# A change to a kernel

A Trainium2 kernel in raw Bass. Each change is traced through the code before it is run; then its result is given, and at the end why.

## The inputs

From the reference program:

~~~python
kernel_name = 'mk_macaron_d1_jaxref_r8_72c62c'
~~~

The reference program's inputs, by name, type and shape:

~~~text
L0_attn_x: float32 [4, 512, 256]
L0_attn_wq_codes: float32 [256, 2048]
L0_attn_wq_scales: float32 [8, 2048]
L0_attn_bq: float32 [2048]
L0_attn_wk_codes: float32 [256, 2048]
L0_attn_wk_scales: float32 [8, 2048]
L0_attn_bk: float32 [2048]
L0_attn_wv_codes: float32 [256, 2048]
L0_attn_wv_scales: float32 [8, 2048]
L0_attn_bv: float32 [2048]
L0_attn_wo_codes: float32 [2048, 256]
L0_attn_wo_scales: float32 [64, 256]
L0_attn_bo: float32 [256]
L0_ffn_router_w: float32 [16, 256]
L0_ffn_gate_w: float32 [16, 256, 128]
L0_ffn_up_w: float32 [16, 256, 128]
L0_ffn_down_w: float32 [16, 128, 256]
L0_ffn_shared_gate_w: float32 [256, 256]
L0_ffn_shared_up_w: float32 [256, 256]
L0_ffn_shared_down_w: float32 [256, 256]
~~~

## The kernel

This version passes the check below. Parts that the changes do not touch are left out, as marked.

~~~python
from contextlib import ExitStack
import concourse.bass as bass
from concourse import mybir
P = 128
F32 = mybir.dt.float32
F32R = mybir.dt.float32r
BF16 = mybir.dt.bfloat16
F16 = mybir.dt.float16
I32 = mybir.dt.int32
U32 = mybir.dt.uint32
ALU = mybir.AluOpType
ACT = mybir.ActivationFunctionType
# ... lines 13 to 16 left out
B, S, D = 4, 512, 256
NTOK = B * S
NT = NTOK // P
KT = D // P
H, HD = 16, 128
QB = S // P
NE, TOPK, FE, FS = 16, 2, 128, 256
HG = 4
NG = H // HG
UNITS = B * H
LN_EPS = 1e-5
ROOT_SEED = float(0x5F3759DF)
SM_SCALE = float(HD) ** -0.5
P_SCALE = 2.0 ** 15
RUNS = 3
SEG = RUNS * NE
REGION = NTOK + P
SPARE = NE * REGION
XROWS = SPARE + P
FILL = P * NE // P
NR = 48
NPAIR = NR // 2
W_SH = KT * 2 * FS + (FS // P) * D
W_EX = KT * 2 * FE + D
CH = W_EX
SH_CHUNKS = W_SH // CH
NCHUNK = SH_CHUNKS + NE
STAGES = 4
RESULTS = 3
EARLY = (1, 2)
FIRST_PRE = 3
SECOND_PRE = 9
PART = 2 * HD
PARTS_G = 4 * HG
C_ID, C_IOTA, C_S = 0, 128, 144
C_T = C_S + SEG + 1
C_FILL = C_T + 2
C_ROW = C_FILL + 2
WORDS = NR // 4
C_NEED = C_ROW + NPAIR + WORDS
C_N = C_NEED + NPAIR
GROUPS = (1, 3) + 5 * (4,)
FIRST_RUN = 4
assert ((QB - 1) * S * TOPK - NE * (P - 1)) / P > 2 * FIRST_RUN - 1
MOST = 20
assert ((QB - 1) * S * TOPK + NE * (P - 1)) // P <= 2 * MOST
# ... lines 63 to 68 stand in the diff
O_SMALL = O_Z + NE * 2 * W_EX
O_T1 = O_Z + 25600
R_WORDS = O_SMALL + 3072
Y_WORDS = NT * D
O_PM = Y_WORDS
O_RAW = O_PM + QB * S
WORK = O_RAW + 3 * CH
def wait(eng, sem, value):
    if value > 0:
        eng.wait_ge(sem, value)
class Carver:
    def __init__(self, tensor, start=0):
        self.t, self.at = tensor, start
    def cut(self, words):
        a = self.t[:, self.at:self.at + words]
        self.at += words
        return a
class Steps:
    def __init__(self, eng, sem):
        self.eng, self.sem, self.n = eng, sem, 0
    def did(self, ins):
        ins.then_inc(self.sem, 1)
        self.n += 1
    def settle(self):
        self.eng.wait_ge(self.sem, self.n)
    def link(self, ins):
        self.did(ins)
        self.settle()
class Views:
    pass
SEMAPHORES = (
    "cst_in rw_in rw tri b_in bo_in bo bias w_hi w_lo e_in dv av pool_steps "
    "pre_in pre_mul pre_out "
    "rstd0 rstda rstd1 ve0 vea ve1 lnact xn_act0 xn_acta xn_act1 xn_dve0 xn_dvea xn_dve1 xn_pool1 "
    "xt0 xta xt1 xt_hi0 xt_hia xt_hi1 xt_lo0 xt_loa xt_lo1 "
    "lg0 lg1 lg_sb rk_sb l_read0 l_read1 hot0 hot1 e2 rank0 rank1 cnt pos0 pos1 posp "
    "tt row behind need there blank fill0 gpos empty fill1 scat0 scat_3 toff0 toff1 "
    "gu silu h h_hi h_lo dn x_add "
    "r_xt r_xhi r_xlo r_gu r_silu r_h r_ht "
    "r_hhi r_hlo r_dn r_ev comb0 comb1 out "
    "wprep q k v s o y q_hi q_lo k_hi k_lo v_hi v_lo max exp sums rsum p_a p_b cast_pool o_hi o_lo y_add sh_out sh_in"
).split()
def build(nc, t):
    with ExitStack() as ctx:
        def sb(name, shape, dt=F32):
            return ctx.enter_context(nc.sbuf_tensor(name, shape, dt))
        m = Views()
        m.X = sb("X", [P, NT, D])
        with nc.sbuf_tensor("under_sh", [P, O_SH], F32), \
             nc.sbuf_tensor("turned0", [P, 2, 2, 2, QB, P], F16) as turned0, \
             nc.sbuf_tensor("under_1", [P, O_T1 - O_SH - QB * S], F32), \
             nc.sbuf_tensor("turned1", [P, 2, 2, 2, QB, P], F16) as turned1:
            m.turned = (turned0, turned1)
        R = sb("R", [P, R_WORDS], F32R)
        work = sb("work", [P, WORK])
        cst = sb("cst", [P, C_N])
        m.cst = cst
        m.ident = cst[:, C_ID:C_ID + P]
        m.iota = cst[:, C_IOTA:C_IOTA + NE]
        m.tri = sb("tri", [P, P], BF16)
        m.one = sb("one", [P, P], BF16)
        m.stats = sb("stats", [P, QB, 6])
        m.mv = sb("mv", [P, NT, 2])
        m.ln = sb("ln", [P, 2, 4, QB])
        m.rstd = sb("rstd", [P, 2, NT])
        m.rw = sb("rw", [P, KT, 2, NE], F32R)
        m.A = sb("A", [P, NT + 1, NE], BF16)
        m.hot = sb("hot", [P, 2, TOPK, QB, NE])
        m.lg = sb("lg", [P, QB, NE])
        m.top = sb("top", [P, QB, 8])
        m.idx = sb("idx", [P, QB, 8], U32)
        m.dl = sb("dl", [P, 3, NT])
        m.wt = sb("wt", [P, TOPK, NT])
        m.pos = sb("pos", [P, TOPK, NT], I32)
        tab = sb("tab", [P, 2 * SEG + 2 + NE + QB])
        runs = sb("runs", [P, QB * NE + 4 * SEG])
        m.tt = sb("tt", [P, 4])
        m.gpos = sb("gpos", [P, TOPK, NT], I32)
        m.fill = sb("fill", [P, 1], I32)
        m.toff = sb("toff", [1, NPAIR], I32)
        m.words = sb("words", [1, WORDS], I32)
        m.need = sb("need", [1, B * RESULTS], I32)
        m.bias = sb("bias", [P, 3, H])
        soft = sb("soft", [P, 3, QB])
        m.mx, m.sm, m.ri = (soft[:, i, :] for i in range(3))
        m.bank = [ctx.enter_context(nc.psum_tensor(f"bank{i}", [P, 512], F32)) for i in range(8)]
# ... lines 155 to 160 left out
        m.any_rows = [R[:, at:at + NT * D].bitcast(F32) for at in (O_XT, O_Z)]
# ... lines 162 to 169 left out
        c = Carver(R, O_Z)
        m.Wv = c.cut(2 * 2 * KT * HG * HD).rearrange("p (g l k n) -> p g l k n", g=2, l=2, k=KT)
        m.V = c.cut(2 * 2 * QB * HG * HD).rearrange("p (i l b n) -> p i l b n", i=2, l=2, b=QB)
        m.Wh = c.cut(HG * 3 * 2 * PART).rearrange("p (h a l n) -> p h a l n", h=HG, a=3, l=2)
        m.qT = c.cut(2 * S).rearrange("p (l n) -> p l n", l=2)
        m.kT = c.cut(2 * S).rearrange("p (l n) -> p l n", l=2)
        m.PT = c.cut(2 * QB * S).rearrange("p (l b n) -> p l b n", l=2, b=QB)
        m.oT = c.cut(2 * S).rearrange("p (l n) -> p l n", l=2)
        assert c.at == O_T1 and O_T1 + QB * S <= R_WORDS and QB * S <= 2 * W_SH
        Yw = work[:, 0:Y_WORDS]
        m.rows = Yw.rearrange("p (t d) -> p t d", t=NT)
        m.sg_later = m.rows[:, NT - 4:NT, :].rearrange("p (j i) d -> p j i d", j=2)
        m.yb = Yw[:, 0:TOPK * QB * D].rearrange("p (b k t d) -> p b k t d", b=1, k=TOPK, t=QB)
        m.xna = Yw[:, TOPK * QB * D:2 * TOPK * QB * D].rearrange("p (b t d) -> p b t d", b=2, t=QB)
        m.pre_raw = Yw[:, 0:2 * W_EX].rearrange("p (b n) -> p b n", b=2)
        m.pre_w = Yw[:, 2 * W_EX:4 * W_EX].rearrange("p (l n) -> p l n", l=2)
        m.bo = Yw[:, 4 * W_EX:4 * W_EX + D]
        Pw = work[:, O_PM:O_RAW]
        m.planes = Pw.bitcast(F16).rearrange("p (q l n) -> p q l n", q=QB, l=2)
        m.tri_one = Pw[:, 0:2 * P]
        m.rwT = Pw[:, 2 * P:2 * P + KT * NE].rearrange("p (k e) -> p k e", k=KT)
        c = Carver(runs)
        m.count = c.cut(QB * NE).rearrange("p (q e) -> p q e", q=QB)
        m.upto = c.cut(SEG).bitcast(I32).rearrange("p (r e) -> p r e", r=RUNS)
        m.length, m.cum, m.ahead = c.cut(SEG), c.cut(SEG), c.cut(SEG)
        c = Carver(tab)
        m.begin, m.shift, m.own, m.skipped = c.cut(SEG + 1), c.cut(SEG), c.cut(NE), c.cut(QB)
        assert CH <= 4 * D
        m.sg_first = Pw[:, 4 * D:4 * D + 2 * S].rearrange("p (j n) -> p j n", j=2)
        c = Carver(Pw)
        m.dnb = c.cut(RESULTS * 2 * D).rearrange("p (b n) -> p b n", b=RESULTS)
        m.hr = c.cut(4 * P).rearrange("p (b j n) -> p b j n", b=2, j=2)
        Rw = work[:, O_RAW:WORK]
        m.stg = [Rw[:, i * CH:(i + 1) * CH] for i in range(3)] + [Pw[:, 0:CH]]
        c = Carver(Rw, 3 * CH - 3 * QB * NE)
        m.lg_sb = c.cut(2 * QB * NE)
        m.rk_sb = c.cut(QB * NE)
        m.hT2 = m.xT[:, :, :, 0:S].rearrange("p l j n -> p j l n")
        m.raw = Rw[:, 0:2 * 4 * PART].rearrange("p (c b n) -> p c b n", c=2, b=4)
        s = {}
        def sem(name):
            s[name] = ctx.enter_context(nc.semaphore(name if len(name) > 2 else f"a_{name}"))
            return s[name]
        for name in SEMAPHORES:
            sem(name)
        m.x_in = [sem(f"x_in{i}") for i in range(QB)]
        m.staged = [sem(f"staged{i}") for i in range(STAGES)]
        m.xs_in = [sem(f"xs_in{i}") for i in range(NT // 2)]
        m.put = [sem(f"put{i}") for i in range(RESULTS)]
        m.y_first = [sem(f"y_first{i}") for i in range(B)]
        m.y_in = [sem(f"y_in{i}") for i in range(B)]
        m.raw_in = [sem(f"raw_in{i}") for i in range(4)]
        m.flipped = [sem(f"flip{h}") for h in range(2)]
        block = ctx.enter_context(nc.Block())
        @block.sync
        def _(sp):
            sync_program(nc, sp, t, m, s)
        @block.gpsimd
        def _(pool):
            pool_program(nc, pool, m, s)
        @block.scalar
        def _(act):
            act_program(nc, act, t, m, s)
        @block.vector
        def _(dve):
            dve_program(nc, dve, m, s)
        @block.tensor
        def _(pe):
            pe_program(nc, pe, m, s)
XS_F = 32 * (NR // NT)
PUT_F = 16 * (NPAIR // RESULTS)
STORE_AT = 11
PART_AT = {13: 0, 15: 1, 17: 2, 19: 3}
COUNT = (2 * QB * NE, 2 * QB * NE + NT * NE)
TABLE = (COUNT[1], COUNT[1] + NPAIR + WORDS)
def chunk_place(m, c):
    if c < SH_CHUNKS:
        return [m.Wsh[:, l, c * CH:(c + 1) * CH] for l in range(2)]
    return [m.We[:, c - SH_CHUNKS, l, :] for l in range(2)]
def shared_banks(f, step):
    if (f, step) == (1, 3):
        return 0, 4
    return (6, 0) if f == 0 and step < EARLY[0] else (0, 6)
def gate_bank(m, f, k):
    late = f == 1 and k >= 2 * EARLY[1]
    return m.bank[(2 if late else 4) + k % 2]
def shared_place(m, f, k):
    if k < 2 * EARLY[f]:
        return m.sg_first[:, k % 2].rearrange("p (i d) -> p i d", i=2)
    return m.sg_later[:, k % 2]
def turned_h(m, f, step):
    return m.hT2 if (f, step) in ((1, 1), (1, 2)) else m.hT
# ... lines 262 to 292 left out
def weight_work():
    work = {1: [("o", 0, 0)], 2: [("o", 0, 1)], 3: [("o", 0, 2)], 4: [("o", 0, 3)]}
    for g in range(1, NG):
        first = 16 * g
        for hh in range(HG):
            at = 4 + hh // 2 if g == 1 else first - 8 + hh // 2
            work.setdefault(at, []).append(("v", g, hh))
        for hh in range(HG):
            work.setdefault(first - HG + hh, []).extend([("q", g, hh), ("k", g, hh)])
        for hh in range(HG):
            work.setdefault(first + max(0, hh - 1), []).append(("o", g, hh))
# ... lines 304 to 312 left out
    return g * PARTS_G + {"v": hh, "q": HG + 2 * hh, "k": HG + 2 * hh + 1, "o": 3 * HG + hh}[kind]
def whole_block(m, u, l, kb):
    return m.turned[u % 2][:, :, :, l, kb, :]
def whole_into(m, l, kb):
    return m.PT[:, l, kb, :].rearrange("p (h q n) -> p h q n", h=2, q=2)
def sync_program(nc, sp, t, m, s):
    def x_load(q):
        sp.dma_start(m.X[:, QB * q:QB * q + QB, :], t["x"][q * S:(q + 1) * S, :]
                     .rearrange("(p t) d -> p t d", p=P)).then_inc(m.x_in[q], 16)
    def chunk(c):
        wait(sp, s["w_lo"], c - STAGES + 1)
        sp.dma_start(m.stg[c % STAGES], t["ffn_w"][:, c * CH:(c + 1) * CH]).then_inc(m.staged[c % STAGES], 16)
    x_load(0)
    x_load(1)
    sp.dma_start(m.cst[:], t["consts"]).then_inc(s["cst_in"], 16)
    sp.dma_start(m.rwT[:], t["router"].rearrange("p (k e) -> p k e", k=KT)).then_inc(s["rw_in"], 16)
    x_load(2)
    sp.dma_start(m.tri_one, t["tri_one"]).then_inc(s["cst_in"], 16)
    chunk(0)
    x_load(3)
    chunk(1)
    chunk(2)
    sp.dma_start(m.bias[:], t["attn_bias"].rearrange("p (a h) -> p a h", a=3)).then_inc(s["b_in"], 16)
    sp.dma_start(m.xs_dram[0][SPARE:XROWS, :], t["empty"][:, 0:D]).then_inc(s["empty"], 16)
    def empty_spare():
        sp.dma_start(m.xs_dram[1][SPARE:XROWS, :], t["empty"][:, 0:D]).then_inc(s["empty"], 16)
    def flip(u, half):
        sp.wait_ge(s["p_a"], QB * u + 2 * half + 2)
        sp.wait_ge(s["p_b"], QB * u + 2 * half + 2)
        wait(sp, s["cast_pool"], 8 * (u - 1))
        sp.dma_start_transpose(m.turned[u % 2][:, half].rearrange("p q l b n -> p (q l b) n"),
                               m.planes[:, 2 * half:2 * half + 2].rearrange("p q l n -> p (q l n)"))\
            .then_inc(m.flipped[half], 16)
    def store(f, p):
        sp.wait_ge(s["r_ev"], NPAIR * f + p + 1)
        if f == 0 and p == FIRST_RUN:
            sp.wait_ge(s["blank"], 16 * BLANKS)
        sp.dma_start(m.y_tiles[2 * p * P:(2 * p + 2) * P, :].rearrange("(j p) d -> p j d", p=P),
                     m.dnb[:, p % RESULTS].rearrange("p (j d) -> p j d", j=2)).then_inc(m.put[p % RESULTS], 16)
    def part(n):
        b = n % 4
        wait(sp, s["wprep"], n - 3)
        sp.dma_start(m.raw[:, :, b, :], t["parts"][n].rearrange("p (c n) -> p c n", c=2)).then_inc(m.raw_in[b], 16)
    def tile_loads(f):
        sp.wait_ge(s[f"toff{f}"], 1)
        sp.wait_ge(s["scat0"], 16 * TOPK * (NT - QB) * (f + 1))
        done = 0
        for group in GROUPS:
            if done == FIRST_RUN:
                sp.wait_ge(s["scat_3"], 16 * TOPK * QB * (f + 1))
                sp.wait_ge(s["empty"], 32 if f else 16)
                sp.wait_ge(s[f"fill{f}"], 16)
            _, words = nc.values_load_multi_w_load_instructions(
                m.toff[0:1, done:done + group], engines=[SP_ENGINE], min_val=0, max_val=(1 << 18) - 1,
                skip_runtime_bounds_check_because="the table ends at the spare tile")
            for p, word in enumerate(words, done):
                places = ((word & 511) * P, (word >> 9) * P)
                for i in (2 * p, 2 * p + 1):
                    if i >= NT:
                        sp.wait_ge(s["r_xt"], NPAIR * f + p - NT // 2 + 1)
                    v = nc.s_assert_within(sp.snap(places[i % 2]), 0, XROWS - P,
                                           skip_runtime_bounds_check_because="the table ends at the spare tile")
                    sp.dma_start(m.rows[:, i % NT, :], m.xs_dram[f][bass.ds(v, P), :]).then_inc(m.xs_in[p % (NT // 2)], 16)
                if p >= STORE_AT:
                    store(f, p - STORE_AT)
                    if f == 0 and p in PART_AT:
                        part(PART_AT[p])
            done += group
        for p in range(NPAIR - STORE_AT, NPAIR):
            store(f, p)
    def presplit(e):
        wait(sp, s["pre_mul"], 2 * (e - 1))
        sp.dma_start(m.pre_raw[:, e % 2, :], t["ffn_w"][:, W_SH + e * W_EX:W_SH + (e + 1) * W_EX])\
            .then_inc(s["pre_in"], 16)
    def presplit_out(e):
        sp.wait_ge(s["pre_mul"], 2 * (e + 1))
        sp.dma_start(m.w_dram[e], m.pre_w.rearrange("p l n -> p (l n)")).then_inc(s["pre_out"], 16)
    sp.wait_ge(s["tri"], 1)
    sp.wait_ge(s["rw"], 2)
    for c in range(3, NCHUNK):
        chunk(c)
    tile_loads(0)
    sp.wait_ge(s["w_lo"], SH_CHUNKS)
    sp.dma_start(m.sh_dram, m.sh_words).then_inc(s["sh_out"], 16)
    for n in range(4, 3 * HG):
        part(n)
    def expert(e):
        sp.dma_start(m.We[:, e].bitcast(F32).rearrange("p l n -> p (l n)"), m.w_dram[e]).then_inc(s["e_in"], 16)
    sp.wait_ge(s["dn"], 2 * QB)
    sp.wait_ge(s["sh_out"], 16)
    for u in range(UNITS):
        flip(u, 0)
        flip(u, 1)
        if u in PRESPLIT:
            presplit_out(PRESPLIT[u])
        for kind, g, hh in WEIGHTS_AT.get(u + 1, ()):
# ... lines 409 to 413 left out
        if u + 1 in PRESPLIT:
            presplit(PRESPLIT[u + 1])
        if u == EMPTY_FROM:
            empty_spare()
        if u == 51:
            sp.wait_ge(s["pre_out"], 16 * NE)
            sp.wait_ge(s["v"], 48)
            expert(0)
        if u == 60:
            sp.wait_ge(s["v"], 64)
            expert(1)
        if u == 61:
            sp.wait_ge(s["o"], UNITS - 4)
            expert(2)
        if u == 62:
            expert(3)
            expert(4)
    sp.wait_ge(s["cast_pool"], 8 * (UNITS - 1))
    sp.dma_start(m.sh_words, m.sh_dram).then_inc(s["sh_in"], 16)
    sp.wait_ge(s["k"], UNITS)
    sp.wait_ge(s["q"], UNITS)
    sp.wait_ge(s["y"], UNITS - 3)
    expert(8)
    sp.wait_ge(s["s"], 4 * UNITS)
    expert(12)
    sp.wait_ge(s["y"], UNITS - 2)
    expert(9)
    sp.wait_ge(s["o"], UNITS)
    for e in (13, 14, 15, 5, 6, 7):
        expert(e)
    sp.wait_ge(s["y"], UNITS - 1)
    expert(10)
    sp.wait_ge(s["y"], UNITS)
    expert(11)
    tile_loads(1)
    for b in range(B):
        out_v = t["out"][b * S:(b + 1) * S, :].rearrange("(p t) d -> p t d", p=P)
        for h in range(2):
            sp.wait_ge(s["comb1"], 2 * b + h + 1)
            if b == B - 1:
                sp.wait_ge(s["x_add"], 4 * QB - 1 + h)
            n = QB * b + 2 * h
            sp.dma_start(out_v[:, 2 * h:2 * h + 2, :], m.X[:, n:n + 2, :]).then_inc(s["out"], 16)
# ... lines 457 to 471 stand in the diff
            .then_inc((m.y_first, m.y_in)[k][b], 16)
    def stored(f, b):
        if b == 0:
            pool.wait_ge(s["need"], f + 1)
        _, counts = nc.values_load_multi_w_load_instructions(
            m.need[0:1, RESULTS * b:RESULTS * (b + 1)], engines=[POOL_ENGINE], min_val=16, max_val=PUT_F * (f + 1))
        for sem, n in zip(m.put, counts):
            pool.wait_ge(sem, n)
            pool.sem_inc(s["there"], 1)
        pool.wait_ge(s["gpos"], TOPK * B * f + TOPK * (b + 1))
    pool.wait_ge(s["cst_in"], 32)
    for q in range(QB):
        pool.wait_ge(s["xn_act0"], QB * (q + 1) - 2)
        pool.wait_ge(s["xn_dve0"], 2)
        pool.wait_ge(s["pos0"], q + 1)
        to_experts(0, q, 0)
        to_experts(0, q, 1)
    pool.wait_ge(s["behind"], 1)
    pool.wait_ge(s["xt_hi0"], KT * QB)
    nc.gpsimd.indirect_dma_start(
        out=m.xs_words[0], out_offset=bass.IndirectOffsetOnAxis(ap=m.fill[:, 0:1], axis=0),
        in_=m.any_rows[0], in_offset=None).then_inc(s["fill0"], 16)
    st = Steps(pool, s["pool_steps"])
    pool.wait_ge(s["b_in"], 16)
    nc.gpsimd.tensor_scalar(m.bias[:, 0, :], m.bias[:, 0, :], SM_SCALE, None, ALU.mult).then_inc(s["bias"], 1)
    nc.gpsimd.tensor_scalar(m.bias[:, 2, :], m.bias[:, 2, :], P_SCALE, None, ALU.mult).then_inc(s["bias"], 1)
    values = [("v", 0, i) for i in range(HG)]
    others = [(a, 0, i) for i in range(HG) for a in "qk"]
    def scaled(kind, g, hh):
        n = part_of(kind, g, hh)
        pool.wait_ge(m.raw_in[n % 4], 16 * (n // 4 + 1))
        codes, scales = m.raw[:, 0, n % 4, :], m.raw[:, 1, n % 4, :]
        if kind == "q":
            st.link(nc.gpsimd.tensor_scalar(scales, scales, SM_SCALE, None, ALU.mult))
        st.link(nc.gpsimd.tensor_tensor(codes, codes, scales, ALU.mult))
    def halved(kind, g, hh):
        codes = m.raw[:, 0, part_of(kind, g, hh) % 4, :]
        if kind == "v":
            wait(pool, s["v"], 16 * g - 16)
            hi, lo = (m.Wv[:, g % 2, l, :, hh * HD:(hh + 1) * HD] for l in range(2))
            src = codes.rearrange("p (k n) -> p k n", k=KT)
        else:
            hi, lo = (m.Wh[:, hh, "qko".index(kind), l, :] for l in range(2))
# ... lines 515 to 524 left out
    def casts(u):
        for half in range(2):
            pool.wait_ge(m.flipped[half], 16 * (u + 1))
        wait(pool, s["o"], u)
        for kb, l in ((0, 0), (0, 1), (1, 0), (1, 1), (2, 0), (2, 1), (3, 0), (3, 1)):
            cast(u, l, kb)
    def presplit(e):
        pool.wait_ge(s["pre_in"], 16 * (e + 1))
        wait(pool, s["pre_out"], 16 * e)
        src = m.pre_raw[:, e % 2, :]
        hi, lo = (m.pre_w[:, l, :].bitcast(F32R) for l in range(2))
        nc.gpsimd.tensor_copy(hi, src).then_inc(s["pre_mul"], 1)
        pool.wait_ge(s["pre_mul"], 2 * e + 1)
        nc.gpsimd.tensor_tensor(lo, src, m.pre_w[:, 0, :], ALU.subtract).then_inc(s["pre_mul"], 1)
    pool.wait_ge(s["blank"], 16 * BLANKS)
    stored(0, 0)
    pool.wait_ge(s["gu"], 2)
    for j in range(TOPK * QB):
        pool.wait_ge(s["r_ev"], SLOW_FROM + j)
        fetch(0, 0, j)
    for value in values:
        scaled(*value)
    pool.wait_ge(s["r_dn"], NPAIR)
    halved(*values[0])
    stored(0, 1)
    pool.wait_ge(s["r_xt"], MOST)
    for j in range(TOPK * QB):
        fetch(0, 1, j)
        if j < HG - 1:
            halved(*values[j + 1])
        else:
            weights(*others[j - HG + 1])
    stored(0, 2)
    pool.wait_ge(s["gu"], 6)
    for j in range(TOPK * QB):
        fetch(0, 2, j)
        if j < HG - 1:
            weights(*others[HG + 1 + j])
    def normalize(q):
        pool.wait_ge(s["rstd1"], q + 1)
        for i in range(QB * q, QB * q + QB):
            nc.gpsimd.tensor_scalar(m.rows[:, i, :], m.X[:, i, :], m.mv[:, i, 0:1], m.rstd[:, 0, i:i + 1],
                                    ALU.subtract, ALU.mult).then_inc(s["xn_pool1"], 1)
        pool.wait_ge(s["xn_pool1"], QB * (q + 1))
    rank = m.rk_sb.rearrange("p (t e) -> p t e", e=NE).unsqueeze(1).broadcast_to([P, TOPK, QB, NE])
    def positions(q):
        g, hot = nc.gpsimd, m.hot[:, q % 2]
        pool.wait_ge(s["rk_sb"], q + 1)
        st.link(g.tensor_tensor(hot, hot, rank, ALU.mult))
        for n in (8, 4, 2, 1):
            st.link(g.tensor_tensor(hot[:, :, :, 0:n], hot[:, :, :, 0:n], hot[:, :, :, n:2 * n], ALU.add))
# ... lines 576 to 581 stand in the diff
    def scatters(q, js):
        for j in js:
            place(q, j // QB, j % QB)
    for t in range(1, UNITS + 1):
        casts(t - 1)
        for part in WEIGHTS_AT.get(t, ()):
            weights(*part)
        if t == 1:
            stored(0, 3)
            pool.wait_ge(s["gu"], 8)
        for j in FETCH_LAST.get(t, ()):
            fetch(0, 3, j)
        for b in BIAS_O.get(t, ()):
            if b == 0:
                pool.wait_ge(s["bo_in"], 16)
            pool.wait_ge(s["y_add"], B)
            xb = m.X[:, QB * b:QB * b + QB, :]
            nc.gpsimd.tensor_tensor(xb, xb, m.bo.unsqueeze(1).broadcast_to([P, QB, D]), ALU.add).then_inc(s["bo"], 1)
        if t in PRESPLIT:
            presplit(PRESPLIT[t])
        if t == 55:
            pool.wait_ge(s["pre_out"], 16 * NE)
            pool.wait_ge(s["bo"], B)
            normalize(0)
        if t == 59:
            normalize(1)
        if t == 60:
            positions(0)
            pool.wait_ge(s["posp"], 1)
            scatters(0, range(2))
        if t == 61:
            scatters(0, range(2, 6))
        if t == 62:
            normalize(2)
            scatters(0, range(6, 8))
        if t == 63:
            positions(1)
            pool.wait_ge(s["posp"], 2)
            scatters(1, range(3))
    scatters(1, range(3, 8))
    pool.wait_ge(s["pos1"], 1)
    to_experts(1, 2, 0)
    to_experts(1, 2, 1)
    pool.wait_ge(s["pos1"], 2)
    pool.wait_ge(s["xn_act1"], 2)
    pool.wait_ge(s["xn_dve1"], 2)
    to_experts(1, 3, 0)
    to_experts(1, 3, 1)
    pool.wait_ge(s["behind"], 2)
    pool.wait_ge(s["e_in"], 16 * NE)
    nc.gpsimd.indirect_dma_start(
        out=m.xs_words[1], out_offset=bass.IndirectOffsetOnAxis(ap=m.fill[:, 0:1], axis=0),
        in_=m.any_rows[1], in_offset=None).then_inc(s["fill1"], 16)
    pool.wait_ge(s["need"], 2)
    _, counts = nc.values_load_multi_w_load_instructions(
        m.need[0:1, 0:RESULTS * B], engines=[POOL_ENGINE], min_val=16, max_val=2 * PUT_F)
    def gathers(b, first):
        for sem, n in zip(m.put, counts[RESULTS * b:RESULTS * (b + 1)]):
            pool.wait_ge(sem, n)
            pool.sem_inc(s["there"], 1)
        pool.wait_ge(s["gpos"], TOPK * B + TOPK * (b + 1))
        for j in range(TOPK * QB):
            if first is not None:
                pool.wait_ge(s["r_ev"], NPAIR + first + j // 2)
            fetch(1, b, j)
    pool.wait_ge(s["gu"], 2 * QB + 4)
    gathers(0, SLOW_FROM)
    gathers(1, SLOW_FROM + 7)
    pool.wait_ge(s["r_xt"], NPAIR + MOST)
    gathers(2, SLOW_FROM + 11)
    pool.wait_ge(s["gu"], 2 * QB + 6)
    gathers(3, None)
def act_program(nc, act, t, m, s):
    X, bank = m.X, m.bank
    lnact = [0]
    def rstd(ph, q):
        ln = m.ln[:, q % 2]
        act.wait_ge(s[f"ve{ph}"], q + 1 - (ph == "a"))
        nc.scalar.activation(ln[:, 1, :], ln[:, 0, :], ACT.Ln).then_inc(s["lnact"], 1)
        lnact[0] += 1
        act.wait_ge(s["lnact"], lnact[0])
        nc.scalar.activation(ln[:, 1, :], ln[:, 1, :], ACT.Exp, scale=-0.5).then_inc(s["lnact"], 1)
        lnact[0] += 1
    def normalize(ph, q, dst, tiles):
        act.wait_ge(s[f"rstd{ph}"], q + 1)
        for i in tiles:
            nc.scalar.activation(dst[:, i, :], X[:, QB * q + i, :], ACT.Identity,
                                 bias=m.rstd[:, 1, QB * q + i:QB * q + i + 1],
                                 scale=m.rstd[:, 0, QB * q + i:QB * q + i + 1]).then_inc(s[f"xn_act{ph}"], 1)
    def xt_hi(ph, q, kt, bk):
        act.wait_ge(s[f"xt{ph}"], KT * q + kt + 1)
        if ph == "a" and q in (2, 3):
            act.wait_ge(s["comb0"], q + 1)
        nc.scalar.activation(m.xT[:, 0, kt, q * S:(q + 1) * S], bank[bk][:], ACT.Copy).then_inc(s[f"xt_hi{ph}"], 1)
    rows_of = lambda q: m.rows[:, QB * q:QB * q + QB, :]
    split = iter(range(NCHUNK))
    def split_hi(count):
        for _, c in zip(range(count), split):
            act.wait_ge(m.staged[c % STAGES], 16 * (c // STAGES + 1))
            nc.scalar.activation(chunk_place(m, c)[0], m.stg[c % STAGES], ACT.Copy).then_inc(s["w_hi"], 1)
    def shared(f, k):
        act.wait_ge(s["gu"], 2 * QB * f + k + 1)
        wait(act, s["h_lo"], 2 * QB * f + k - 1)
        nc.scalar.activation(shared_place(m, f, k), halves(gate_bank(m, f, k)[:]), ACT.Silu).then_inc(s["silu"], 1)
    def shared_hi(f, k):
        act.wait_ge(s["h"], 2 * QB * f + k + 1)
        if (f, k // 2) == (1, 3):
            act.wait_ge(s["r_dn"], 2 * NPAIR)
        else:
            wait(act, s["dn"], 2 * QB * f + 2 * (k // 2))
        nc.scalar.activation(halves(turned_h(m, f, k // 2)[:, k % 2, 0, :]), shared_place(m, f, k), ACT.Copy).then_inc(s["h_hi"], 1)
    def tiles(f):
        for p in range(-1, NPAIR + 2):
            if p + 1 < NPAIR:
                b = (p + 1) % 2
                act.wait_ge(s["r_xt"], NPAIR * f + p + 2)
                wait(act, s["r_gu"], NPAIR * f + p)
# ... lines 699 to 703 left out
            if 0 <= p < NPAIR:
                b = p % 2
                act.wait_ge(s["r_gu"], NPAIR * f + p + 1)
                wait(act, s["r_ht"], NPAIR * f + p - 1)
# ... lines 708 to 711 left out
            if 0 <= p - 1 < NPAIR:
                b = (p - 1) % 2
                act.wait_ge(s["r_ht"], NPAIR * f + p)
                wait(act, s["r_dn"], NPAIR * f + p - 2)
# ... lines 716 to 722 left out
            if 0 <= p - 2:
                b = (p - 2) % RESULTS
                act.wait_ge(s["r_dn"], NPAIR * f + p - 1)
                wait(act, m.put[b], PUT_F * f + 16 * ((p - 2) // RESULTS))
                nc.scalar.activation(m.dnb[:, b], bank[6 + p % 2][:], ACT.Copy).then_inc(s["r_ev"], 1)
# ... lines 728 to 735 left out
    normalize(0, 0, rows_of(0), (0, 1))
# ... lines 737 to 740 left out
    for r0 in range(2 * FIRST_RUN * P, NR * P, REGION):
        r1 = min(r0 + REGION, NR * P)
        nc.scalar.dma_start(m.y_tiles[r0:r1, :].rearrange("(p a) d -> p (a d)", p=P),
                            t["empty"][:, 0:(r1 - r0) // P * D]).then_inc(s["blank"], 16)
    normalize(0, 1, rows_of(1), range(QB))
# ... lines 746 to 748 left out
    normalize(0, 2, rows_of(2), range(QB))
    xt_his(0, 2, 0)
    rstd(0, 3)
    normalize(0, 3, rows_of(3), range(QB))
# ... lines 753 to 780 left out
    def v_hi(n, bk=0):
        act.wait_ge(s["v"], n + 1)
        wait(act, s["o"], 4 * (n // 4) - 4)
        nc.scalar.activation(m.V[:, n // 4 % 2, 0, n % 4, :], bank[bk][:], ACT.Copy).then_inc(s["v_hi"], 1)
    def qk_hi(bk, dst, name, u, which):
        h = HG * group_of(u) + u % HG
        act.wait_ge(s[name], u + 1)
        wait(act, s["s"], 4 * u)
        nc.scalar.activation(dst[:, 0, :], bank[bk][:], ACT.Identity, bias=m.bias[:, which, h:h + 1],
                             scale=1.0).then_inc(s[f"{name}_hi"], 1)
    def exp_(u, qb):
        act.wait_ge(s["max"], 4 * u + (qb + 1))
        wait(act, s["rsum"], 2 * (u - 1) + qb // 2 + 1)
# ... lines 794 to 800 left out
    def p_a(u, qb):
        act.wait_ge(s["rsum"], 2 * u + qb // 2 + 1)
        wait(act, m.flipped[qb // 2], 16 * u)
        nc.scalar.activation(m.planes[:, qb, 0, :], s_bank(m, qb)[:], ACT.Copy, scale=m.ri[:, qb:qb + 1])\
            .then_inc(s["p_a"], 1)
    def o_hi(u):
        h = HG * group_of(u) + u % HG
        act.wait_ge(s["o"], u + 1)
        wait(act, s["y"], u)
        nc.scalar.activation(m.oT[:, 0, :], bank[1][:], ACT.Identity, bias=m.bias[:, 2, h:h + 1],
                             scale=1.0).then_inc(s["o_hi"], 1)
    def extra(event, bk):
# ... lines 813 to 815 left out
        elif kind in ("Ta", "T1"):
            xt_hi(kind[1], *at, bk)
        elif kind == "L1":
            act.wait_ge(s["lg1"], at[0] + 1)
            wait(act, s["l_read1"], at[0])
            nc.scalar.activation(m.lg_sb, bank[bk][:, 0:2 * QB * NE], ACT.Copy).then_inc(s["lg_sb"], 1)
        else:
            act.wait_ge(s["rank1"], at[0] + 1)
            wait(act, s["posp"], at[0])
# ... lines 825 to 878 left out
    normalize("1", 3, rows_of(3), (2, 3))
# ... lines 880 to 894 left out
def dve_program(nc, dve, m, s):
# ... lines 896 to 925 left out
    def rstd_step(u, step):
# ... lines 927 to 935 left out
        elif step == 1:
            st.settle()
            st.did(v_.tensor_tensor(b, a, r0, ALU.mult))
        elif step == 2:
# ... lines 940 to 973 left out
    iota = m.iota.unsqueeze(1).unsqueeze(1).broadcast_to([P, TOPK, QB, NE])
# ... lines 975 to 986 left out
    def marked(f, q):
# ... lines 988 to 995 left out
        best = m.idx[:, :, 0:TOPK].rearrange("p t k -> p k t").unsqueeze(3).broadcast_to([P, TOPK, QB, NE])
# ... lines 997 to 999 left out
    def positions(f, q, rank):
        hot = m.hot[:, q % 2]
        dve.wait_ge(s[f"rank{f}"], q + 1)
        st.link(v_.tensor_tensor(hot, hot, rank.unsqueeze(1).broadcast_to([P, TOPK, QB, NE]), ALU.mult))
# ... lines 1004 to 1017 left out
    def behind():
        st.link(v_.scalar_tensor_tensor(out=m.own, in0=m.iota, scalar=c1[:, C_FILL:C_FILL + 1],
                                        in1=count[:, QB - 1, :], op0=ALU.is_equal, op1=ALU.mult))
        st.link(v_.reduce_sum(m.tt[:, 0:1], m.own, AX_X))
        v_.tensor_scalar(m.fill[:], m.tt[:, 0:1], c1[:, C_FILL + 1:C_FILL + 2], float(D), ALU.add, ALU.mult)\
            .then_inc(s["behind"], 1)
    def shifts():
# ... lines 1025 to 1028 left out
        last = SEG - NE
        st.did(v_.tensor_copy(m.shift[:, 0:1], at[:, 0:1]))
        st.did(v_.tensor_tensor(m.shift[:, 1:NE], at[:, 1:NE], at[:, last:SEG - 1], ALU.subtract))
        st.did(v_.tensor_tensor(m.shift[:, NE:SEG], at[:, NE:SEG], at[:, 0:last], ALU.subtract))
    def needs(f):
# ... lines 1034 to 1045 left out
        st.link(v_.reduce_max(m.tt[:], ends, AX_X))
        over = flat[:, 0:B * NPAIR].rearrange("p (b n) -> p b n", b=B)
        st.link(v_.tensor_tensor(over, m.tt[:].unsqueeze(2).broadcast_to([P, B, NPAIR]),
# ... lines 1049 to 1051 left out
        v_.tensor_scalar(m.need[:], stores[0:1, :], 16.0, float(PUT_F * f), ALU.mult, ALU.add).then_inc(s["need"], 1)
    def in_tiles(f, k, q):
# ... lines 1054 to 1065 left out
        v_.tensor_tensor(m.gpos[:, k, tokens], m.pos[:, k, tokens], m.skipped, ALU.add).then_inc(s["gpos"], 1)
    def tables(f):
        past, off = m.tt[:, 0:1], m.tt[:, 1:2]
# ... lines 1069 to 1081 left out
        st.link(v_.reduce_sum(m.tt[:, 3:4], ahead, AX_X))
        v_.tensor_scalar(off, m.tt[:, 3:4], c1[:, C_T + 1:C_T + 2], float(SPARE), ALU.add, ALU.min)\
            .then_inc(s["tt"], 1)
    def tables_row(f):
        dve.wait_ge(s["row"], f + 1)
# ... lines 1087 to 1107 left out
    def shared_add(f, step):
        for i in range(2):
            dve.wait_ge(s["dn"], 2 * QB * f + 2 * step + i + 1)
            x2 = X[:, QB * step + 2 * i:QB * step + 2 * i + 2, :].rearrange("p t d -> p (t d)")
            v_.scalar_tensor_tensor(out=x2, in0=bank[shared_banks(f, step)[1] + i][:], scalar=0.5, in1=x2, op0=ALU.mult, op1=ALU.add)\
                .then_inc(s["x_add"], 1)
    def tiles(f):
        for p in range(-1, NPAIR + 1):
# ... lines 1116 to 1124 left out
            if f == 1 and p == 1:
                shared_add(1, 1)
# ... lines 1127 to 1135 left out
            if p - 2 in range(B * TOPK):
                in_tiles(f, p % TOPK, (p - 2) // TOPK)
            if p == B * TOPK + 2:
# ... lines 1139 to 1151 left out
    def combine_block(f, b, k, i):
        if i == 0:
            dve.wait_ge((m.y_first, m.y_in)[k][b], 16 * QB * (f + 1))
# ... lines 1155 to 1164 left out
        elif f == 0 and k == 1 and i == QB - 1:
# ... lines 1166 to 1231 left out
    shared_add(0, 0)
    tables_row(0)
    behind()
# ... lines 1235 to 1247 left out
    shared_add(0, 1)
# ... lines 1249 to 1267 left out
    def max_(u, qb):
        dve.wait_ge(s["s"], 4 * u + (qb + 1))
        wait(dve, s["exp"], 4 * u + qb - 3)
        v_.reduce_max(m.mx[:, qb:qb + 1], s_bank(m, qb)[:], AX_X, negate=True).then_inc(s["max"], 1)
    def rsum(u, half):
# ... lines 1273 to 1275 left out
        wait(dve, s["p_a"], done - 4)
        wait(dve, s["p_b"], done - 4)
        v_.reciprocal(m.ri[:, pair], m.sm[:, pair]).then_inc(s["rsum"], 1)
    def p_b(u, qb):
        dve.wait_ge(s["p_a"], 4 * u + (qb + 1))
        wait(dve, m.flipped[qb // 2], 16 * u)
# ... lines 1282 to 1295 left out
    def extra(event, bk):
# ... lines 1297 to 1299 left out
        elif kind in ("Ta", "T1"):
# ... lines 1301 to 1327 left out
    shared_add(0, 2)
# ... lines 1329 to 1338 left out
    shared_add(0, 3)
# ... lines 1340 to 1379 left out
            between(u, 1)
            p_b(u, 3)
            if u in LATE:
                extra(LATE[u], 2)
            between(u, 2)
            between(u, 3)
        if 5 <= u < UNITS and u % 4 == 1:
            y_add(u // 4 - 1)
        if u in STATS_END:
            ph, q = STATS_END[u]
            dve.wait_ge(s["y_add"], 13 + q)
            st.settle()
            statistics(ph, q)
            variance(ph, q)
        if u == UNITS:
            choose(1, 2, lg4(bank[3][:, 0:2 * QB * NE]))
    positions(1, 2, K0)
    y_add(UNITS // 4 - 1)
    dve.wait_ge(s["y_add"], UNITS // 4)
    st.settle()
    statistics("1", 3)
    variance("1", 3)
    rstd("1", 3)
    dve.wait_ge(s["rstd1"], QB)
    normalize("1", 3, m.rows[:, 3 * QB:4 * QB, :], (0, 1))
    xt_los("1", 3, 2)
    shared_mul(1, 0)
    choose(1, 3, L0)
    shared_mul(1, 1)
    positions(1, 3, K0)
    counted(1, CNT)
    tables(1)
    tables_row(1)
    behind()
    counted_first(CNT)
    shared_lo(1, 0)
    shared_lo(1, 1)
    shared_mul(1, 2)
    shared_mul(1, 3)
    shared_add(1, 0)
    tiles(1)
    shared_lo(1, 5)
    combine_half(1, 1, 0)
# ... lines 1423 to 1431 stand in the diff
    st.settle()
    shared_add(1, 3)
    combine_half(1, 3, 1)
def product(nc, out, pairs, first=True):
    n = len(pairs)
    for i, (ah, al, bh, bl) in enumerate(pairs):
        nc.tensor.matmul(out, ah, bh, start=(i == 0 and first), stop=False)
        nc.tensor.matmul(out, ah, bl, start=False, stop=False)
        last = nc.tensor.matmul(out, al, bh, start=False, stop=(i == n - 1))
    return last
def pe_program(nc, pe, m, s):
    bank, xT, ident = m.bank, m.xT, m.ident
    def transposed(ph, q, kt, bk, src):
        for i in range(QB):
            last = nc.tensor.transpose(bank[bk][:, i * P:(i + 1) * P], src[:, i, kt * P:(kt + 1) * P], ident)
        last.then_inc(s[f"xt{ph}"], 1)
    rows_of = lambda q: m.rows[:, QB * q:QB * q + QB, :]
    xna = lambda b: m.xna[:, b % 2]
    def logits(f, q, out):
        n = 2 * NE
        for kt in range(KT):
            pe.wait_ge(s[f"xt_lo{f}"], KT * q + kt + 1)
            both, hi = m.rw[:, kt].rearrange("p l e -> p (l e)"), m.rw[:, kt, 0, :]
            for i in range(QB):
                tok = slice(q * S + i * P, q * S + (i + 1) * P)
                if kt == 0:
                    nc.tensor.matmul(out[:, i * n:(i + 1) * n], xT[:, 0, kt, tok], both, start=i == 0, stop=False)
                nc.tensor.matmul(out[:, i * n:i * n + NE], xT[:, 1, kt, tok], hi, start=False, stop=False)
                if kt > 0:
                    last = nc.tensor.matmul(out[:, i * n:(i + 1) * n], xT[:, 0, kt, tok], both, start=False,
                                            stop=i == QB - 1)
        last.then_inc(s[f"lg{f}"], 1)
    def ranks(f, q, out):
        pe.wait_ge(s[f"hot{f}"], q + 1)
        flat = m.A[:].rearrange("p t e -> p (t e)")
        at = (1 + QB * q) * NE
        nc.tensor.matmul(out, m.tri[:], flat[:, at:at + 64], start=True, stop=False)
        for back in range(QB * q + QB, 1, -1):
            a = max(0, back - 1 - QB * q) * NE
            nc.tensor.matmul(out[:, a:64], m.one[:], flat[:, at - back * NE + a:at - back * NE + 64],
                             start=False, stop=False)
        nc.tensor.matmul(out, m.one[:], flat[:, at - NE:at - NE + 64], start=False, stop=True)\
            .then_inc(s[f"rank{f}"], 1)
    def counts(f, out):
        nc.tensor.matmul(out, m.one[:], m.A[:].rearrange("p t e -> p (t e)")[:, NE:(NT + 1) * NE], start=True, stop=True)\
            .then_inc(s["cnt"], 1)
    def tables_row(f):
        pe.wait_ge(s["tt"], f + 1)
        at, row = TABLE[0], m.cst[:, C_ROW:C_ROW + NPAIR + WORDS]
        nc.tensor.matmul(bank[2][0:1, at:at + NPAIR], m.tt[:, 1:2], row[:, 0:NPAIR], start=True, stop=True)
        nc.tensor.matmul(bank[2][0:1, at + NPAIR:TABLE[1]], m.tt[:, 0:1], row[:, NPAIR:], start=True, stop=True)\
            .then_inc(s["row"], 1)
    Wg = [m.Wsh[:, l, 0:W_SH - 2 * D].rearrange("p (k g n) -> p k g n", k=KT, g=2) for l in range(2)]
    Wd = [m.Wsh[:, l, W_SH - 2 * D:W_SH].rearrange("p (j n) -> p j n", j=2) for l in range(2)]
    def gate_up(f, k):
        step, j = k // 2, k % 2
        wait(pe, s["h"], 2 * QB * f + k - 1)
        tok = slice(step * S, (step + 1) * S)
        for g, out in ((0, gate_bank(m, f, k)), (1, bank[shared_banks(f, step)[0] + j])):
            last = product(nc, out[:], [(Wg[0][:, kt, g, j * P:(j + 1) * P], Wg[1][:, kt, g, j * P:(j + 1) * P],
                                         xT[:, 0, kt, tok], xT[:, 1, kt, tok]) for kt in range(KT)])
        last.then_inc(s["gu"], 1)
    def down(f, step):
        pe.wait_ge(s["h_lo"], 2 * QB * f + step * 2 + 2)
        h_ = turned_h(m, f, step)
        for i in range(2):
            if (f, step) != (1, 3):
                wait(pe, s["x_add"], 2 * QB * f + 2 * (step - 1) + i + 1)
            for qb in (2 * i, 2 * i + 1):
                tok = slice(qb * P, (qb + 1) * P)
                last = product(nc, bank[shared_banks(f, step)[1] + i][:, (qb % 2) * D:(qb % 2 + 1) * D],
                               [(h_[:, j, 0, tok], h_[:, j, 1, tok], Wd[0][:, j, :], Wd[1][:, j, :])
                                for j in range(2)])
            last.then_inc(s["dn"], 1)
# ... lines 1506 to 1511 left out
    def tiles(f, word):
        def expert(tile):
            return pe.snap((word[tile // 4] >> (6 * (tile % 4))) & (NE - 1), min_val=0, max_val=NE - 1)
        for p in range(-1, NPAIR + 2):
            if p + 1 < NPAIR:
                b = (p + 1) % 2
                wait(pe, s["r_xlo"], NPAIR * f + p)
                if f == 1 and p < 1:
                    pe.wait_ge(s["h"], 2 * QB + p + 4)
                pe.wait_ge(m.xs_in[(p + 1) % (NT // 2)], XS_F * f + 32 * ((p + 1) // (NT // 2) + 1))
                for j in range(2):
                    i = 2 * (p + 1) + j
                    for kt in range(KT):
                        at = (j * KT + kt) * P
                        last = nc.tensor.transpose(bank[b][:, at:at + P], m.rows[:, i % NT, kt * P:(kt + 1) * P], ident)
                last.then_inc(s["r_xt"], 1)
            if 0 <= p < NPAIR:
# ... lines 1529 to 1532 left out
                elif p == 0:
                    pe.wait_ge(s["e_in"], 16 * NE)
                pe.wait_ge(s["r_xlo"], NPAIR * f + p + 1)
                wait(pe, s["r_h"], NPAIR * f + p - 1)
                for j in range(2):
                    gu = [[m.We[:, bass.ds(es[j], 1), l, kt * 2 * FE:(kt + 1) * 2 * FE].rearrange("p a n -> p (a n)")
                           for l in range(2)] for kt in range(KT)]
                    last = product(nc, bank[2 + b][:, j * 2 * FE:(j + 1) * 2 * FE],
                                   [(m.xsT[:, b, 0, j, kt * P:(kt + 1) * P], m.xsT[:, b, 1, j, kt * P:(kt + 1) * P],
                                     gu[kt][0], gu[kt][1]) for kt in range(KT)])
                last.then_inc(s["r_gu"], 1)
                if f == 1 and p == 0:
                    down(1, 1)
            if 0 <= p - 1 < NPAIR:
                b = (p - 1) % 2
                pe.wait_ge(s["r_h"], NPAIR * f + p)
                wait(pe, s["r_hlo"], NPAIR * f + p - 2)
                for j in range(2):
                    last = nc.tensor.transpose(bank[4 + b][:, j * P:(j + 1) * P], m.hr[:, b, j, :], ident)
                last.then_inc(s["r_ht"], 1)
            if f == 1 and p in (NPAIR - 1, NPAIR):
                gate_up(1, 4 + p - NPAIR + 1)
            if 0 <= p - 2:
# ... lines 1556 to 1560 left out
                wait(pe, s["r_ev"], NPAIR * f + p - 3)
                for j in range(2):
                    dw = [m.We[:, bass.ds(es[j], 1), l, KT * 2 * FE:W_EX].rearrange("p a n -> p (a n)")
                          for l in range(2)]
                    last = product(nc, bank[6 + b][:, j * D:(j + 1) * D],
                                   [(m.hrT[:, b, 0, j * P:(j + 1) * P], m.hrT[:, b, 1, j * P:(j + 1) * P],
                                     dw[0], dw[1])])
                last.then_inc(s["r_dn"], 1)
# ... lines 1569 to 1571 left out
    def first(q):
        pe.wait_ge(s["xn_act0"], QB * (q + 1) - 2)
        pe.wait_ge(s["xn_dve0"], 2)
        for kt in range(KT):
            wait(pe, s["xt_lo0"], KT * (q - 1) + kt + 1)
            transposed("0", q, kt, kt, rows_of(q))
    def first_logits(q):
        wait(pe, s["l_read0"], q)
        logits(0, q, L0)
    def first_ranks(q):
        wait(pe, s["pos0"], q)
        ranks(0, q, K0)
    first(0)
    pe.wait_ge(s["rw"], 2)
    first_logits(0)
    first(1)
# ... lines 1588 to 1590 left out
    first(2)
# ... lines 1592 to 1595 left out
    first(3)
# ... lines 1597 to 1609 left out
    pe.wait_ge(s["r_ev"], NPAIR)
# ... lines 1611 to 1627 left out
        it, jb = n // 4, n % 4
# ... lines 1629 to 1634 left out
    def scores(u, qb):
        wait(pe, s["p_b"], 4 * (u - 1) + qb + 1)
# ... lines 1637 to 1649 left out
    def out_proj(u):
# ... lines 1651 to 1653 left out
        if hh == 0:
            wait(pe, s["y_add"], u // 4)
# ... lines 1656 to 1663 left out
    def extra(event, bk):
# ... lines 1665 to 1667 left out
        elif kind == "Ta":
# ... lines 1669 to 1671 left out
        elif kind == "T1":
            q, kt = at
            pe.wait_ge(s["xn_pool1"], QB * (q + 1))
            transposed("1", q, kt, bk, rows_of(q))
        elif kind == "L1":
# ... lines 1677 to 1679 left out
    def read(event):
# ... lines 1681 to 1683 left out
        elif kind == "V":
            pe.wait_ge(s["v_lo"], at[0] + 1)
        elif kind in ("Ta", "T1"):
            pe.wait_ge(s["xt_lo" + kind[1]], KT * at[0] + at[1] + 1)
        elif kind == "L1":
# ... lines 1689 to 1719 left out
    for u in range(1, PERIODS):
# ... lines 1721 to 1727 left out
        if u + 1 < UNITS:
            prepared(u + 1)
            wait(pe, s["o_lo"], u - 1)
# ... lines 1731 to 1758 left out
    transposed("1", 3, 0, 2, rows_of(3))
    pe.wait_ge(s["pos1"], 1)
    transposed("1", 3, 1, 3, rows_of(3))
# ... lines 1762 to 1774 left out
    pe.wait_ge(s["r_ev"], 2 * NPAIR)
# ... lines 1776 to 1792 left out
def kernel(**inputs):
# ... lines 1794 to 1817 left out
    arrays = {
# ... lines 1819 to 1821 left out
        "empty": np.zeros((P, REGION // P * D), np.float32),
# ... lines 1823 to 1836 left out
~~~

## The check

Each version is built for the chip and then run in the instruction-level simulator with its race detector on. The run must end, and the outputs must be finite and agree with the reference within bounds. A version can fail by a data race, a semaphore race, a deadlock, NaN or inf, wrong values, a read of memory that it has not written, or a refusal by the build. The simulator fills memory that was never written with NaN and refuses most reads of bytes that still belong to an earlier tile.

## Change 1, to the kernel above

~~~diff
--- before.py
+++ after.py
@@ -63,6 +63,7 @@
 BLANKS = -(-(NR - 2 * FIRST_RUN) * P // REGION)
 COMBINE_AT = {21: (0, 1, 2), 22: (3, 4, 5), 23: (6, 7)}
 SLOW_FROM = 9
+IN_FLIGHT = 4
 O_XT = 0
 O_SH = O_XT + 2 * KT * NTOK
 O_Z = O_SH + 2 * W_SH
@@ -457,15 +458,27 @@
     sp.wait_ge(s["out"], 2 * 16 * B)
 def pool_program(nc, pool, m, s):
     rows_of = lambda q: m.rows[:, QB * q:QB * q + QB, :]
+    def room(f, q, j):
+        early, last = TOPK * (NT - QB), TOPK * QB
+        n = last * q + j - IN_FLIGHT
+        if 0 <= n < early:
+            pool.wait_ge(s["scat0"], 16 * (early * f + n + 1))
+        elif n >= early:
+            pool.wait_ge(s["scat_3"], 16 * (last * f + n - early + 1))
     def to_experts(f, q, k):
         for i in range(QB):
             n = QB * q + i
+            room(f, q, QB * k + i)
             nc.gpsimd.indirect_dma_start(
                 out=m.xs_dram[f], out_offset=bass.IndirectOffsetOnAxis(ap=m.pos[:, k, n:n + 1], axis=0),
                 in_=rows_of(q)[:, i, :], in_offset=None).then_inc(s["scat0" if q < QB - 1 else "scat_3"], 16)
     def fetch(f, b, j):
         k, i = j // QB, j % QB
         n = QB * b + i
+        if k == 1:
+            pool.wait_ge(m.y_first[b], 16 * QB * f + 16 * (i + 1))
+        elif b > 0:
+            pool.wait_ge(m.y_in[b - 1], 16 * QB * f + 16 * (i + 1))
         nc.gpsimd.indirect_dma_start(
             out=landing(m, f, b, k, i), out_offset=None, in_=m.y_tiles,
             in_offset=bass.IndirectOffsetOnAxis(ap=m.gpos[:, k, n:n + 1], axis=0))\
@@ -576,6 +589,7 @@
         g.tensor_copy(m.pos[:, :, QB * q:QB * q + QB], hot[:, :, :, 0]).then_inc(s["posp"], 1)
     def place(q, k, i):
         n = QB * q + i
+        room(1, q, QB * k + i)
         nc.gpsimd.indirect_dma_start(
             out=m.xs_dram[1], out_offset=bass.IndirectOffsetOnAxis(ap=m.pos[:, k, n:n + 1], axis=0),
             in_=rows_of(q)[:, i, :], in_offset=None).then_inc(s["scat0" if q < QB - 1 else "scat_3"], 16)
@@ -1423,9 +1437,9 @@
     combine_half(1, 1, 1)
     shared_mul(1, 6)
     shared_mul(1, 7)
-    shared_add(1, 2)
     shared_lo(1, 6)
     shared_lo(1, 7)
+    shared_add(1, 2)
     combine_half(1, 2, 0)
     combine_half(1, 2, 1)
     combine_half(1, 3, 0)
~~~

### Trace

1. The diff, hunk by hunk.
 - `IN_FLIGHT = 4` is a new constant.
 - `room(f, q, j)` is a new Pool helper that waits on `scat0` or `scat_3`. `to_experts` calls it before each scatter.
 - `fetch` gains a wait on `m.y_first[b]` for `k == 1`, or on `m.y_in[b - 1]` for `k == 0, b > 0`.
 - `place` gains `room(1, q, QB * k + i)`.
 - On the Vector queue, `shared_add(1, 2)` moves from before `shared_lo(1, 6)` and `shared_lo(1, 7)` to after them. It touches banks 6 and 7, X tiles 8 to 11 and `x_add`.

2. Constants: NTOK = 2048, NT = 16, QB = 4, TOPK = 2. In `room`, `early` = 2*12 = 24 and `last` = 8, so n = 8q + j - 4. These match the counts in `tile_loads`, which waits for `scat0` at 16*24*(f+1) and `scat_3` at 16*8*(f+1).

3. Values of `room` for f = 0.
 - q=0, j=0..3: n = -4..-1, no wait.
 - q=0, j=4: n=0, `scat0` >= 16. Four scatters (j=0..3) have been issued.
 - q=1, j=0: n=4, `scat0` >= 80, with eight issued (128 possible).
 - q=2, j=7: n=19, `scat0` >= 320, with 23 issued.
 - q=3, j=0..3: n=20..23, `scat0` >= 336..384, with all 24 issued.
 - q=3, j=4..7: n=24..27, `scat_3` >= 16..64, with 4..7 issued.
 Every target is reachable from scatters already issued on Pool.

4. Values for f = 1. The base is 384 on `scat0` and 128 on `scat_3`. Is the call order the numbering order? `scatters(0, range(2))`, `(2, 6)` and `(6, 8)`, then q=1 as `range(3)` and `range(3, 8)`, then `to_experts(1, 2, 0)` and `(1, 2, 1)`, then q=3. With j = QB*k + i this runs 0 to 31 unbroken. The first wait is q=0, j=4: `scat0` >= 400, with 28 issued in all (448). No wait asks for an unissued scatter, so `room` cannot deadlock on its own.

5. Values in `fetch`. For f=0, b=0: j=0..3 have no new wait, and j=4 waits `y_first[0]` >= 16 after all four first gathers are issued. j=7 waits >= 64. For b=1, j=0 waits `y_in[0]` >= 16 with `y_in[0]`'s four gathers issued, and j=3 waits >= 64. For f=1 the base is 16*4 = 64, so b=2, j=5 waits `y_first[2]` >= 96. These are reachable too.

6. Question: can each intermediate value be met by only one set of increments? At q=0, j=4 of f=0, four scatters are in flight, all with `.then_inc(..., 16)` on `scat0`. The wait is for 16. The DMA page of the Trainium skill says that each of the 16 engines posts its own +1 as its share lands, and that two in-flight DMAs sharing one semaphore let a wait for the earlier one pass on the later one's increments. The value 16 may therefore be nine from scatter 0 and seven from scatters 1 to 3. The wait names no definite scatter.

7. Does something else order those four scatters? Between calls in `to_experts(0, 0, 0)` stands only `room`, which does nothing for n < 0. They share Pool's queue, but the skill's DMA page states that DMAs through the same engine or queue are not ordered in their writes, and that nothing orders DMAs across the 16 engines. Issue order does not close the question.

8. A middle trip: before q=1, j=0, `scat0` >= 80 is asked for. Passing `scat0` >= 64 earlier did not prove that scatters 0 to 3 had landed, since scatters 4 to 6 could supply part of the 64. Scatters up to 7 can contribute to 80. The ambiguity carries along the stream.

9. How do the printed waits of the passing kernel treat shared DMA semaphores? `tile_loads` waits for the whole of `scat0`, with the last block separated onto `scat_3`. `combine_block` waits 16 * QB * (f + 1), all gathers of one (b, k). `xs_in` waits for both 16s of its pair, and `m.put`, `m.raw_in`, `m.staged` are per slot. `e_in` is waited for at 16 * NE. Where the total is awaited, every contributor has finished. The new waits at 16, 32 and 48 of 64 are different in kind. Some lines are left out, so this concerns printed waits only.

10. The same in `fetch`: before j=4, `y_first[0]` has four gathers in flight and is asked for >= 16. Only i=3 (>= 64) is a full total. `y_in[b - 1]` repeats it at 16, 32 and 48.

11. Does the fault corrupt data? Scatters read `rows_of(q)` and write distinct rows, and consumers keep their full-count waits. Gathers land where they landed before, and `combine_block` keeps its full wait. The new waits only throttle, so values would not change. The ambiguous wait remains a semaphore race in its own right.

12. Vector move: does `shared_lo(1, 6)` depend on `shared_add(1, 2)`? `shared_hi(1, 6)` waits for `h` and `r_dn` >= 2*NPAIR, not `x_add`. `down(1, 3)` skips the `x_add` wait by `if (f, step) != (1, 3)` and writes banks 4 and 5, while `shared_add(1, 2)` reads banks 6 and 7. `down(1, 2)` needs `h_lo` >= 14, given by `shared_lo(1, 5)` earlier. The printed lines show no cycle. The body of `shared_lo` is left out.

13. Next neighbour: `combine_half(1, 2, 0)` now directly follows the write to X tiles 8 to 11. Apart from the printed wait for the gathers, its blocks' waits are in left-out lines. The printed `shared_add(1, 3)` followed by `combine_half(1, 3, 1)` has the same adjacency on X, and moving two `shared_lo` calls removes no wait on `x_add` visible here. This place stays undecided but secondary.

14. Weighing: counts are reachable, operands are unchanged and no new memory is touched. The finding is the partial waits on a DMA semaphore shared by four in-flight transfers, met first at `room(0, 0, 4)` on `scat0` >= 16. The forecast is a semaphore race. The doubt is whether the detector holds same-queue Pool DMAs as ordered in completion; in that case the version would pass.

Verdict before the run: it fails with a semaphore race (chance of passing: 33 in 100).

### Result

The version failed with a semaphore race.

~~~text
SemaphoreRace: Pool (I-2011) waits for semaphore $165 scat0 >= 16, which can be met by Pool (I-1999) (incremented it to 16) and also by Pool (I-2008) (incremented it to 64): on hardware the wait may pass after either.
~~~

## Trying a fix

Step 6 found it: in `room`, q=0, j=4 asks `scat0` >= 16 while I-1999 through I-2008 may together raise it to 64. Step 10 has the same slip in `fetch`. Each wait must cover every increment issued so far, so both need throttling in whole batches.

~~~diff
--- before.py
+++ after.py
@@ -461,9 +461,11 @@
     def room(f, q, j):
         early, last = TOPK * (NT - QB), TOPK * QB
-        n = last * q + j - IN_FLIGHT
-        if 0 <= n < early:
-            pool.wait_ge(s["scat0"], 16 * (early * f + n + 1))
-        elif n >= early:
-            pool.wait_ge(s["scat_3"], 16 * (last * f + n - early + 1))
+        n = last * q + j
+        if n == 0 or n % IN_FLIGHT:
+            return
+        if n <= early:
+            pool.wait_ge(s["scat0"], 16 * (early * f + n))
+        else:
+            pool.wait_ge(s["scat_3"], 16 * (last * f + n - early))
     def to_experts(f, q, k):
         for i in range(QB):
@@ -476,8 +478,8 @@
         k, i = j // QB, j % QB
         n = QB * b + i
-        if k == 1:
-            pool.wait_ge(m.y_first[b], 16 * QB * f + 16 * (i + 1))
-        elif b > 0:
-            pool.wait_ge(m.y_in[b - 1], 16 * QB * f + 16 * (i + 1))
+        if i == 0 and k == 1:
+            pool.wait_ge(m.y_first[b], 16 * QB * (f + 1))
+        elif i == 0 and b > 0:
+            pool.wait_ge(m.y_in[b - 1], 16 * QB * (f + 1))
         nc.gpsimd.indirect_dma_start(
             out=landing(m, f, b, k, i), out_offset=None, in_=m.y_tiles,
~~~

At `room(0, 0, 4)` the wait is now `scat0` >= 64 with exactly four scatters issued, and later increments follow it on Pool. The gathers likewise wait for 64 or 128, every contributor included, so at most four of a stream stay in flight. Two risks remain: `FETCH_LAST`, left out, must likely issue j in ascending order, and the moved `shared_add(1, 2)` now stands directly before `combine_half(1, 2, 0)`, whose waits, apart from the printed one for the gathers, are left out. Both look acceptable. Chance of passing: 84 in 100.

The patched version passed the check.

The run confirms that whole-batch totals remove the race; it was not run on a chip. "so both need throttling in whole batches" is too strong: one semaphore per slot would also do. The patch cures the fault but adds more order than needed: the fifth transfer waits for all four, so the sliding overlap is given up. That `FETCH_LAST` ascends was a guess at left-out lines. No run tested the `fetch` hunk or the moved `shared_add(1, 2)` alone.

## Why change 1 failed

The deciding rule is in the Trainium skill's DMA page: two DMAs in flight on one semaphore can meet the earlier one's wait between them, and one queue does not order their writes. Before the change, `scat0` and `scat_3` had no partial waits in the printed lines; `tile_loads` awaited full totals.

On a chip the wait may pass early, but the printed lines use it only to limit scatters in flight; consumers still await full totals. Data harm is therefore unlikely (not run).

The trace in hindsight. The forecast was right. Steps 6 and 7 decided it and hold. The recount agrees: 80, 320, 400 with 448 issued, and 96 for b=2, j=5. Step 14's doubt, whether the checker takes Pool's DMAs as ordered in completion, is settled by the message: it does not. The waits of step 10 in `fetch` were mended in the same try, and their own failure was not run. Steps 12 and 13 rested partly on left-out bodies; the patched version keeps the moved `shared_add(1, 2)` and passed, so the check found no fault in that order.

To carry over. When a change limits DMAs in flight by waiting on a shared semaphore, check for each wait whether transfers beyond the awaited total can already have been issued without being ordered after the completion of those it counts; if so, the value names no definite transfer. Either await the total of all that were issued, or give each in-flight slot its own semaphore, which keeps a sliding window.
